# A change to a kernel

A Trainium2 kernel in raw Bass. Each change is traced through the code before it is run; then its result is given, and at the end why.

## The kernel

This version passes the check below. Parts that the changes do not touch are left out, as marked.

~~~python
import math
from contextlib import ExitStack, contextmanager
from dataclasses import dataclass
import numpy as np
import concourse.bass as bass
from concourse import mybir
F32 = mybir.dt.float32
BF16 = mybir.dt.bfloat16
ALU = mybir.AluOpType
ACT = mybir.ActivationFunctionType
AX = mybir.AxisListType
FIRST, LAST = 0, 12
B, N, D = 4, 512, 128
TOK = B * N
TILES = TOK // 128
QT = N // 128
CTX, CD = 77, 96
IPA = 4
NH = 16
# ... lines 20 to 25 left out
BANK_ST, BANK_PV, BANK_V, BANK_A = 2, 4, 6, 7
RING = {"V": (6, 0, 1, 2), "A": (7, 3, 4, 5)}
# ... lines 28 to 39 left out
def half_turn(w, dh):
    v = w.reshape(w.shape[0], -1, 2, dh // 2)
    return v[:, :, ::-1].reshape(w.shape)
def rope_tables(dh):
# ... lines 44 to 46 left out
    cos, sin = np.zeros((128, N), np.float32), np.zeros((128, N), np.float32)
    for r0 in range(0, 128, dh):
        cos[r0:r0 + dh] = np.cos(ang)
        sin[r0:r0 + dh] = np.sin(ang)
        sin[r0:r0 + dh // 2] = -np.sin(ang[:dh // 2])
    return cos, sin
def repeat_heads(w):
    return np.repeat(w.reshape(128, 4, 8), 4, axis=1).reshape(128, 128)
def slopes():
    start = 2.0 ** (-2.0 ** (-(math.log2(NH) - 3)))
    return [8.0 * start * start ** i for i in range(NH)]
# ... lines 58 to 65 left out
def head_mask():
    of_four = np.kron(np.tile(np.eye(4), (4, 1)), np.ones((8, 1)))
    return np.concatenate([np.kron(np.eye(NH), np.ones((8, 1))), of_four], 1)
def half_mask():
    return np.kron(np.eye(2), np.ones((64, 1)))
def pieces(stage, a):
    g = lambda n: a[f"{stage}_{n}"]
    if stage == "L0_attn":
        return dict(wq=g("Wq").T, wk=g("Wk").T, wv=g("Wv").T, wp=g("Wp").T, bp=row(g("bp")),
                    gam=np.stack([g("gq"), g("gk"), g("gv")], 1), bet=np.stack([g("bq"), g("bk"), g("bv")], 1),
                    blocks=np.kron(np.eye(16), np.ones((8, 8))))
    if stage == "L0_xattn":
        wkv, bkv = g("Wkv").reshape(NH, 2, 8, CD), g("bkv").reshape(NH, 2, 8)
        return dict(wq=g("Wq").T, wk=wkv[:, 0].reshape(128, CD).T,
                    wv=wkv[:, 1].reshape(128, CD).T, wo=g("Wo").T,
                    bq=per_head(g("bq")), bk=per_head(bkv[:, 0]), bv=per_head(bkv[:, 1]),
                    bo=over_rows(g("bo")), heads=head_mask())
    if stage == "L0_ffn":
        qkv = g("qkv_weight")
        k, v = (np.repeat(qkv[128 + 32 * i:160 + 32 * i].reshape(4, 8, 128), 4, axis=0).reshape(128, 128).T for i in (0, 1))
        return dict(n1w=g("ln1_weight").reshape(-1, 1), n1b=g("ln1_bias").reshape(-1, 1),
# ... lines 87 to 89 left out
    if stage == "L1_attn":
        return dict(win=g("Win"), wg=g("Wg"), wout=g("Wout"), wdt=g("Wdt"), wbc=np.concatenate([g("Wb"), g("Wc")], 1), a=g("A"),
                    bin=g("b_in").reshape(-1, 1), bg=g("bg").reshape(-1, 1), convw=g("convw"),
                    convb=g("convb").reshape(-1, 1), bdt=g("bdt").reshape(-1, 1),
                    bb=np.broadcast_to(g("bb"), (128, 16)), bc=np.broadcast_to(g("bc"), (128, 16)), bout=row(g("bout")))
    if stage == "L1_xattn":
        return dict(wq=g("Wq"), wk=g("Wk"), wv=g("Wv"), wo=g("Wo"), bq=per_head(g("bq")), bk=per_head(g("bk")),
                    bv=per_head(g("bv")), bo=over_rows(g("bo")), heads=head_mask())
    if stage == "L1_ffn":
        return dict(n1w=g("ln1_w").reshape(-1, 1), n2w=g("ln2_w").reshape(-1, 1),
                    wq=g("wq").T, wk=g("wk").T, wv=g("wv").T, wo=g("wo").T, router=g("gate_w").T,
                    w1=kv_cols(g("w1").transpose(0, 2, 1), 256), w3=kv_cols(g("w3").transpose(0, 2, 1), 256),
                    w2=rows_tiled(g("w2").transpose(0, 2, 1).reshape(-1, 128)))
    if stage == "L2_attn":
        w, b = g("w_qkv").reshape(128, NH, 3, 64), g("b_qkv").reshape(NH, 3, 64)
        q, k, v = (w[:, :, i].reshape(128, 1024) for i in range(3))
# ... lines 106 to 113 stand in the diff
                    bo=over_rows(g("bout")), heads=half_mask())
    if stage == "L2_ffn":
        cos, sin = rope_tables(8)
        return dict(n1w=g("g1").reshape(-1, 1), n2w=g("g2").reshape(-1, 1),
                    wq=g("wq"), wqt=half_turn(g("wq"), 8), wk=repeat_heads(g("wk")), wkt=repeat_heads(half_turn(g("wk"), 8)),
                    wv=g("wv"), wo=g("wo"),
                    router=g("gate"), w1=kv_cols(g("w1"), 384), w3=kv_cols(g("w3"), 384),
                    w2=rows_tiled(g("w2").reshape(-1, 128)), cos=cos, sin=sin)
    if stage == "L3_attn":
        return dict(wq=g("Wq"), wk=g("Wk"), wvt=g("Wv").T, wr=g("Wr"))
    if stage == "L3_xattn":
        alpha = np.concatenate([np.broadcast_to(g(f"{n}_alpha"), (128, 1)) for n in "qkvo"], 1)
        ups = np.concatenate([g("q_up"), g("k_up"), g("v_up")], 0)
# ... lines 127 to 130 left out
        return dict(wqt=rows_tiled(np.ascontiguousarray(g("Wq").T)), wk=g("Wk"), wki=g("Wk_ipa"), wv=g("Wv"), wvi=g("Wv_ipa"),
# ... lines 132 to 134 left out
    return dict(router=g("router_weight").T, ebias=np.broadcast_to(g("e_bias"), (128, 16)),
# ... lines 136 to 152 left out
    before = np.broadcast_to((np.arange(16)[None, :] < np.arange(16)[:, None]).astype(np.float32).reshape(1, 256), (128, 256))
# ... lines 154 to 170 left out
def phase(k):
# ... lines 172 to 174 left out
    for sem in s.names.values():
# ... lines 176 to 183 left out
def load_weights(k, i):
    if i >= LAST:
        return
    cols = k.wd[i].shape[1]
    k.nc.sync.dma_start(k.W[i % 2][:, 0:cols], k.wd[i]).then_inc(k.w_loaded[i], 16)
def normalise(k, i, src, dst, eps, rms=False, scale=None, shift=None, store=False, prefetch=None):
    nc = k.nc
    w, w_ready = weights(k, i)
    P = k.P
    half = TILES // 2
# ... lines 194 to 196 left out
    with ExitStack() as st, phase(k) as (block, s):
        sb = lambda n, *shape: st.enter_context(nc.sbuf_tensor(f"{n}_{k.serial}", [128, *shape], F32))
# ... lines 199 to 201 left out
        def _(sp):
            if prefetch is not None:
                load_weights(k, prefetch)
            if store:
                sp.wait_ge(s("norm_v"), sum(len(t) for t in on_v))
                sp.wait_ge(s("norm_a"), sum(len(t) for t in on_a))
                sp.dma_start(k.out, dst[:]).then_inc(k.stored, 16)
                sp.wait_ge(k.stored, 16)
        def turned(eng, c):
            eng.wait_ge(s("turned"), c + 1)
            return k.XT[:, N * c:N * (c + 1)], P[:, c, :]
# ... lines 213 to 257 left out
        def _(a):
            if scale is not None and not store:
                w_ready(a)
            for h in range(2):
# ... lines 262 to 267 left out
                for t in on_a[h]:
                    a.activation(dst[:, t, :], src[:, t, :], ACT.Identity, scale=rstd[:, t:t + 1],
                                 bias=0.0 if rms else nmr[:, t:t + 1]).then_inc(s("norm_a"), 1)
# ... lines 271 to 274 left out
        def _(pe):
            if not store:
                for c in range(4):
# ... lines 278 to 281 left out
                    last.then_inc(s("turned"), 1)
class Attention:
# ... lines 284 to 318 left out
    def pe(self, pe, s, b):
        k, H, nk, kp = self.k, self.H, self.nk, self.kp
        P, QA, KA, VA, PT = k.P, k.QA, k.KA, k.VA, k.PT
# ... lines 322 to 324 left out
        bank = {"V": BANK_V, "A": BANK_A}
# ... lines 326 to 349 left out
        sb, tb = [0], [0]
        def scores(h, u):
            pe.wait_ge(s("max_done"), b * H * self.units + sb[0] + 1)
            bk = self.s_banks[sb[0] % self.s_ring]
            sb[0] += 1
            q, kk = self.operand(QA, h, R0), self.operand(KA, h, R0)
            if self.units == 1:
                for t in range(QT):
                    last = pe.matmul(P[:, bk, nk * t:nk * (t + 1)], q[:, 128 * t:128 * (t + 1)], kk[:, 0:nk],
                                     start=True, stop=True)
            else:
                w = 128 * (u + 1) if self.causal else nk
                last = pe.matmul(P[:, bk, 0:w], q[:, 128 * u:128 * (u + 1)], kk[:, 0:w], start=True, stop=not self.causal)
                if self.causal:
                    last = pe.matmul(P[:, bk, w - 128:w], k.identb[:], k.maskq[:], start=False, stop=True)
            last.then_inc(s("score"), 1)
        def transposed(h, t):
            n = b * H * self.kt + tb[0]
            bk = BANK_ST + tb[0] % 2
# ... lines 369 to 394 left out
        def values(h, tiles):
            if tiles[0] == 0:
                pe.wait_ge(s("exp_done"), (b * H + h + 1) * self.kt + 2)
            for g in range(self.ns):
                if tiles[0] == 0 and h % self.pg == 0:
                    pe.wait_ge(s("pv_read"), (b * (H // self.pg) + h // self.pg) * self.ns + g + 1)
                p = 32 * (h % self.pg) if self.narrow else 0
                m = 32 if self.narrow else self.vc
                for t in tiles:
                    w = self.width(t)
                    last = pe.matmul(P[p:p + m, BANK_PV + g, N - w:N], VA[:, t, h // self.vrep, m * g:m * (g + 1)],
                                     PT[:, h % self.slots, t, N - w:N], start=t == 0, stop=t == self.kt - 1)
                if tiles[-1] == self.kt - 1:
                    last.then_inc(s("value"), 1)
# ... lines 409 to 485 left out
    def dve(self, v, s, b):
        k, H = self.k, self.H
        P = k.P
        cnt, own, sb = [0], [0], [0]
# ... lines 490 to 501 left out
        for j in self.jobs:
            if j["ch"] != "V":
                continue
            bk = RING["V"][cnt[0] % len(RING["V"])]
# ... lines 506 to 512 left out
            if kind == "cols":
                v.tensor_scalar(j["dst"], ps, j["bias"], None, ALU.add).then_inc(s("v_free"), 1)
            elif kind == "pair":
                v.tensor_copy(j["dst"][0], P[0:64, bk, 0:j["n"]])
                v.tensor_copy(j["dst"][1], P[64:128, bk, 0:j["n"]]).then_inc(s("v_free"), 1)
            elif kind == "halves":
                v.tensor_scalar(j["dst"][0], ps[0:64, :], j["bias"][0:64, :], None, ALU.add)
                v.tensor_scalar(j["dst"][1], ps[64:128, :], j["bias"][64:128, :], None, ALU.add).then_inc(s("v_free"), 1)
            elif kind == "rows":
                v.tensor_copy(j["dst"], ps.rearrange("p (h d) -> p h d", d=self.dh)).then_inc(s("v_free"), 1)
            elif kind == "split":
                parts, bias = j["dst"], 0.0 if j["bias"] is None else j["bias"]
# ... lines 525 to 528 left out
            elif kind == "rope1":
                v.scalar_tensor_tensor(k.R1, ps, j["bias"], j["tab"], ALU.add, ALU.mult).then_inc(s("v_free"), 1)
            elif kind in ("half1", "half2"):
                r = k.PT[:, j["n_pair"] % 2, 0 if kind == "half1" else 1, :]
                v.scalar_tensor_tensor(r, ps, j["bias"], j["tab"], ALU.add, ALU.mult).then_inc(s("v_free"), 1)
                if kind == "half2":
                    v.wait_ge(s("v_free"), b * self.n_v + cnt[0] + 1)
                    r0 = k.PT[:, j["n_pair"] % 2, 0, :]
                    v.tensor_tensor(r0, r0, r, ALU.add).then_inc(s("roped"), 1)
            else:
                step(v.scalar_tensor_tensor(k.R2, ps, j["bias"], j["tab"], ALU.add, ALU.mult))
                step(v.tensor_tensor(k.R1, k.R1, k.R2, ALU.add))
                split(k.R1, j["dst"])
        def maxima(h, u):
            sb[0] += 1
            v.wait_ge(s("score"), b * H * self.units + sb[0])
            bk = self.s_banks[(sb[0] - 1) % self.s_ring]
# ... lines 546 to 578 left out
        def divide(h):
            dh, vc = self.dh, self.vc
            for u in range(self.tr_units):
# ... lines 582 to 585 left out
                if self.narrow:
                    ps = P[:, tr, :].rearrange("p (t h c) -> p t h c", h=GROUP, c=32)
                    g = h // GROUP
                    v.reciprocal(k.rc[:], ps[:, :, :, dh]).then_inc(s("recip"), 1)
                    v.wait_ge(s("recip"), n + 1)
# ... lines 591 to 596 left out
                if self.ns == 1:
                    r = k.rc[:, 0:nt, 0]
                    v.reciprocal(r, ps[:, :, dh]).then_inc(s("recip"), 1)
                    v.wait_ge(s("recip"), n + 1)
                    v.tensor_tensor(o, ps[:, :, 0:dh], r.unsqueeze(2).to_broadcast([128, nt, dh]), ALU.mult).then_inc(s("norm_done"), 1)
                else:
                    r0, r1 = k.rc[:, 0:nt, 0], k.rc[:, 0:nt, 1]
                    v.reciprocal(r0, ps[:, :, dh])
                    v.reciprocal(r1, ps[:, :, 2 * vc - 1]).then_inc(s("recip"), 1)
                    v.wait_ge(s("recip"), 2 * n + 1)
                    t2 = k.seg2[:, 0:nt, :]
                    v.tensor_tensor(o, ps[:, :, 0:dh], r0.unsqueeze(2).to_broadcast([128, nt, dh]), ALU.mult)
                    v.tensor_tensor(t2, ps[:, :, vc:2 * vc - 1], r1.unsqueeze(2).to_broadcast([128, nt, dh]), ALU.mult).then_inc(s("recip"), 1)
                    v.wait_ge(s("recip"), 2 * n + 2)
# ... lines 611 to 623 left out
        for c in range(self.nf):
            if self.ot_ch[c] == "V":
                full()
                v.tensor_copy(k.OT[:, c, :], P[:, RING["V"][c // 2 % 4], :]).then_inc(s("v_free"), 1)
# ... lines 628 to 637 left out
    def act(self, a, s, b):
        k, H = self.k, self.H
        P = k.P
# ... lines 641 to 644 left out
        for j in self.jobs:
            if j["ch"] == "R":
                n = j["n_pair"]
                a.wait_ge(s("roped"), b * self.n_rope + n + 1)
                a.activation(j["dst"][0], k.PT[0:64, n % 2, 0, :], ACT.Copy)
                a.activation(j["dst"][1], k.PT[64:128, n % 2, 0, :], ACT.Copy).then_inc(s("rope_taken"), 1)
            if j["ch"] != "A":
                continue
            bk = RING["A"][cnt[0] % len(RING["A"])]
            full()
            ps = P[0:j["m"], bk, 0:j["n"]]
            if j["kind"] == "cols":
                a.activation(j["dst"], ps, ACT.Identity, bias=j["bias"]).then_inc(s("a_free"), 1)
            elif j["kind"] == "cast":
                a.activation(j["dst"], ps, ACT.Copy).then_inc(s("a_free"), 1)
            elif j["kind"] == "halves":
                a.activation(j["dst"][0], ps[0:64, :], ACT.Identity, bias=j["bias"][0:64, :])
                a.activation(j["dst"][1], ps[64:128, :], ACT.Identity, bias=j["bias"][64:128, :]).then_inc(s("a_free"), 1)
            elif j["kind"] == "pair":
                a.activation(j["dst"][0], P[0:64, bk, 0:j["n"]], ACT.Copy)
                a.activation(j["dst"][1], P[64:128, bk, 0:j["n"]], ACT.Copy).then_inc(s("a_free"), 1)
            else:
                a.activation(j["dst"], ps.rearrange("p (h d) -> p h d", d=self.dh), ACT.Copy).then_inc(s("a_free"), 1)
        tb = [0]
        def exponentials(h):
            for t in range(self.kt):
                tb[0] += 1
                w = self.width(t)
                a.wait_ge(s("clipped" if self.clip else "score_t"), b * H * self.kt + tb[0] + (2 if self.clip else 0))
                if t == 0:
                    a.wait_ge(s("value"), (b * H + h + 1) * self.ns)
                src = k.C2[0:self.kp, h % 2, :] if self.clip else P[0:self.kp, BANK_ST + (tb[0] - 1) % 2, 0:w]
                a.activation(k.PT[0:self.kp, h % self.slots, t, N - w:N], src, ACT.Exp, scale=self.scale).then_inc(s("exp_done"), 1)
        def copy_out(h):
            m = 128 if self.narrow else self.vc
            for g in range(self.ns):
                a.wait_ge(s("value"), (b * H + h + self.slots) * self.ns + g + 1)
                slot = g if self.ns == 2 else h // self.pg % 2
                a.activation(k.OA[0:m, slot, :], P[0:m, BANK_PV + g, :], ACT.Copy).then_inc(s("pv_read"), 1)
# ... lines 684 to 690 left out
        for c in range(self.nf):
            if self.ot_ch[c] == "A":
                full()
                a.activation(k.OT[:, c, :], P[:, RING["A"][c // 2 % 4], :], ACT.Copy).then_inc(s("a_free"), 1)
# ... lines 695 to 699 left out
    def run(self, i, prefetch=None, once=None, kaug=None):
        k, nc = self.k, self.k.nc
        w, w_ready = weights(k, i)
        ctx = self.nk < 128
        n_consts = self.ns + 1 + (1 if ctx or self.narrow else 0)
        with phase(k) as (block, s):
            @block.sync
            def _(sp):
                if self.narrow:
                    sp.dma_start(k.SEL[:, 0], k.sel_in[0]).then_inc(s("select"), 16)
                    sp.dma_start(k.SEL[:, 1], k.sel_in[1]).then_inc(s("select"), 16)
                if prefetch is not None:
                    load_weights(k, prefetch)
                if kaug is not None:
                    sp.wait_ge(s("keys_zero"), 1)
                    sp.dma_start(k.KA[64:64 + self.aug, 0:self.H, 0:self.nk], kaug).then_inc(s("kaug"), 16)
# ... lines 716 to 733 left out
            def _(v):
                w_ready(v)
                self.dve_start(v, s)
                if ctx:
                    v.memset(k.PT[64:128, :, :, :], 0.0).then_inc(s("zeros"), 1)
# ... lines 739 to 778 left out
def narrow_jobs(k, w, kv, nk, vcols, rope=False):
# ... lines 780 to 792 left out
    for t in range(-(-nk // 128)):
# ... lines 794 to 799 left out
        jobs.append(dict(ch="A", kind="rows", m=kp, n=vcols, mms=mms, dst=k.VA[0:kp, t, 0:vcols // 8, 0:8]))
    for side, dst, parts, n in ((0, k.QA, k.PQ, N), (1, k.KA, k.PK, nk)):
        for p in range(NH // 2):
            d = dst[:, p, 0:n] if side == 0 else (dst[0:64, 2 * p, 0:n], dst[64:128, 2 * p + 1, 0:n])
            jobs.append(dict(ch="A" if side == 0 else "VA"[p % 2], kind="cast" if side == 0 else "halves", m=128, n=n, dst=d, bias=k.max_rows,
                             needs=(side + 1) * (2 if rope else 1),
# ... lines 806 to 809 left out
def attention_buffers(k, narrow, nk, heads, vheads, vc, clip=False, rope=False, segments=False):
    kt = -(-nk // 128)
    with ExitStack() as st:
        k.serial += 1
        def sb(name, shape, dt=F32):
            return st.enter_context(k.nc.sbuf_tensor(f"{name}_{k.serial}", shape, dt))
# ... lines 816 to 819 left out
        k.PT = sb("PT", [128, 4 if narrow and kt == QT else 2, kt, N])
        nf = heads * (8 if narrow else 64) // 128
        k.O = sb("O", [128, QT, nf * 128])
        k.OT = k.PT[:].rearrange("p a t n -> p (a t) n") if nf == 2 * kt else sb("OT", [128, nf, N])
        if narrow:
            k.MB, k.MF = sb("MB", [128, QT, NH // 2, 128], BF16), sb("MF", [128, QT, NH])
            k.SEL = sb("SEL", [128, 2, NH // 2 * 3 * 128], BF16)
            k.PQ, k.PK = sb("PQ", [128, 3, N], BF16), sb("PK", [128, 3, nk], BF16)
            k.R1 = sb("R1", [128, N])[:]
            k.R2 = sb("R2", [128, N])[:] if rope else None
# ... lines 830 to 842 left out
def ffn_attention(k, i, causal, rope, vrep):
    w, _ = weights(k, i)
    vh = NH // vrep
    with attention_buffers(k, True, N, NH, vh, 32, rope=rope):
        Attention(k, NH, 8, N, 8 ** -0.5, causal=causal, vrep=vrep, jobs=narrow_jobs(k, w, "x", N, vh * 8, rope=rope),
                  wo=w["wo"], src=k.X, dst=k.Hs, static=self_static(k)).run(i, prefetch=i + 1)
def l2_attn(k, i):
    nc, P = k.nc, k.P
    w, w_ready = weights(k, i)
    PAIRS = NH // 2
    ITEMS = B * PAIRS
    SC = 192 ** -0.5
    BANK_S, BANK_T, BANK_O, BANK_Y, BANK_P = 0, 2, 4, 6, 7
# ... lines 856 to 865 stand in the diff
            return k.XT[:, N * b:N * (b + 1)] if t is None else k.XT[:, N * b + 128 * t:N * b + 128 * (t + 1)]
        def cols(n):
            g = n % PAIRS
            return slice(128 * g, 128 * (g + 1))
        def piece(n, h, u):
# ... lines 871 to 879 stand in the diff
            for g in range(PAIRS):
                last = pe.matmul(P[:, BANK_Y, 0:128], w["bv"][:, g:g + 1].to_broadcast([128, 128]), w["wo"][:, 128 * g:128 * (g + 1)],
# ... lines 882 to 896 stand in the diff
            def turn(n, j):
                u = QT - 1 - j
                pe.wait_ge(s("shares"), QT * n + j + 1)
                pe.wait_ge(s("t_out"), 2 * (QT * n + j))
                for h in range(2):
                    for t in range(u + 1):
                        last = pe.transpose(P[:, BANK_T + h, 128 * t:128 * (t + 1)], piece(n, h, u)[:, 128 * t:128 * (t + 1)], k.ident[:])
                last.then_inc(s("turned"), 1)
            def scores(n, j):
                u = QT - 1 - j
                pe.wait_ge(s("roped"), 2 * n + 2)
                pe.wait_ge(s("biased"), 2 * (QT * n + j))
                wd = 128 * (u + 1)
                for h in range(2):
                    r = slice(64 * h, 64 * h + 64)
                    last = pe.matmul(P[:, BANK_S + h, 0:wd], QR[r, n % 2, 128 * u:128 * (u + 1)], KR[r, n % 2, 0:wd], start=True, stop=True)
                last.then_inc(s("score"), 1)
            def weighted(n, t):
                if t == 0:
                    pe.wait_ge(s("t_out"), 2 * QT * (n + 1))
                    if n >= 2:
# ... lines 918 to 924 stand in the diff
            def result(n):
                b, g = n // PAIRS, n % PAIRS
                pe.wait_ge(s("o_out"), n + 1)
                if g == 0:
                    pe.wait_ge(s("added"), b) if b else pe.wait_ge(s("const_out"), 1)
                for t in range(QT):
# ... lines 931 to 971 stand in the diff
                v.wait_ge(s("exp"), 2 * (QT * n + j + 1))
                if n >= 2:
                    v.wait_ge(s("shares"), QT * (n - 2) + j + 1)
                v.reciprocal(RC[:, n % 2, u, :], SM[:, n % 2, u, :]).then_inc(s("recip"), 1)
            def add(b):
                v.wait_ge(s("y"), PAIRS * (b + 1))
                if b == 0:
# ... lines 979 to 996 stand in the diff
                u = QT - 1 - j
                a.wait_ge(s("turned"), QT * n + j + 1)
                if n >= 2:
                    a.wait_ge(s("o"), n - 1)
                for h in range(2):
                    a.activation(PT[:, n % 2, h, 0:u + 1, 128 * u:128 * (u + 1)],
                                 P[:, BANK_T + h, 0:128 * (u + 1)].rearrange("p (t q) -> p t q", q=128), ACT.Copy).then_inc(s("t_out"), 1)
            def exponentials(n, j):
                u = QT - 1 - j
                if n >= 2:
                    a.wait_ge(s("recip"), QT * (n - 2) + j + 1)
                for h in range(2):
# ... lines 1009 to 1043 stand in the diff
                for h in range(2):
# ... lines 1045 to 1058 stand in the diff
    with k.nc.sbuf_tensor("al", [128, 4], F32) as al, phase(k) as (block, s):
        @block.tensor
        def _(pe):
            w_ready(pe)
            for c in range(8):
                last = pe.matmul(P[:, c // 4, 128 * (c % 4):128 * (c % 4 + 1)], w["ups"][0:RANK, 128 * c:128 * (c + 1)], w["downs"][0:RANK, :],
                                 start=True, stop=True)
                if c % 4 == 3:
                    last.then_inc(s("product"), 1)
            for n in (1, 2):
                r = slice(RANK * n, RANK * (n + 1))
                for u in range(2):
                    pe.matmul(P[0:CD, 2 * n + u, :], w["downs"][r, 0:CD], w["ups"][r, 512 * u:512 * (u + 1)],
                              start=True, stop=True).then_inc(s("product"), 1)
# ... lines 1073 to 1078 left out
        def _(v):
            w_ready(v)
            v.tensor_scalar(al[:], w["alpha"], 1.0 / RANK, None, ALU.mult).then_inc(s("al"), 1)
            v.wait_ge(s("al"), 1)
            for n in range(8):
                name, rows = (("wqt", 128), ("wk", CD), ("wv", CD), ("wo", 128))[n // 2]
# ... lines 1085 to 1108 left out
def context_attention(k, i, c):
    nc, P = k.nc, k.P
    w, w_ready = weights(k, i)
    U, UB, H, SC = c.units, c.in_batch, c.heads, c.dh ** -0.5
# ... lines 1113 to 1134 left out
    with ExitStack() as st, phase(k) as (block, s):
        sb = lambda n, *sh: st.enter_context(nc.sbuf_tensor(f"x{n}_{k.serial}", [128, *sh], F32))
        ED = 3 if c.narrow else 2
        E, PT, VP = sb("e", ED, 16, CTX), sb("pt", 2, 10, 128), sb("vp", 2, 10, 128)
        PN = E if c.narrow else sb("pn", ED, 16 * CTX)
        MX, SM, RC = (sb(n, 2, len(c.segs), 16) for n in ("mx", "sm", "rc"))
# ... lines 1141 to 1150 left out
        def turned(e, n):
            t, a, rows, _ = chunks[n]
            if c.narrow:
                return e.rearrange("p h j -> p (h j)")[:, a:a + rows]
            at = 64 * (H * t + 2 * a) if rows == 128 else 1024 + LEFT * (H * t + a)
            return e[:, at:at + rows]
# ... lines 1157 to 1162 left out
        def _(pe):
            w_ready(pe)
            for n, o in enumerate(outs):
                kind, p = o[0], int(o[1:] or 0)
                cols = slice(128 * p, 128 * (p + 1))
# ... lines 1168 to 1170 left out
                if len(c.segs) == 1:
                    pe.matmul(dst, w["w" + kind][:, cols], k.CT[:, 0, :], start=True, stop=True).then_inc(s("prep"), 1)
                else:
                    pe.matmul(dst, w["w" + kind][:, cols], k.CT[:, 1, :], start=True, stop=False)
                    pe.matmul(dst, w["w" + kind + "i"][:, cols], k.CT[:, 2, :], start=False, stop=True).then_inc(s("prep"), 1)
            pe.wait_ge(s("prep_a"), len(outs) // 2)
            pe.wait_ge(s("prep_v"), len(outs) // 2)
            def keys(b):
                if at[f"keys {b}"]:
                    pe.wait_ge(s("t_free"), at[f"keys {b}"])
                if c.narrow:
                    pe.matmul(P[:, 4, :], w["wq"], k.XT[:, N * b:N * (b + 1)], start=True, stop=True).then_inc(s("t_full"), 1)
# ... lines 1183 to 1189 left out
            def values(b):
                pe.wait_ge(s("t_free"), at[f"values {b}"])
                pe.wait_ge(s("built_v"), b + 1)
                for n in range(folded):
                    bk, cols = bank(n)
                    r = rows_of[n]
                    if c.narrow:
                        mms = [(VB[:, b % 2].rearrange("p h j -> p (h j)")[:, 128 * n:128 * n + r], w["wo"])]
                    elif n < c.pairs:
                        mms = [(VM[:, b % 2, n, :], w["wo"][:, 128 * n:128 * (n + 1)])]
                    else:
                        h0, hs = left[n - c.pairs]
                        mms = [(VL[:, b % 2, H * LEFT * p + LEFT * h0:H * LEFT * p + LEFT * (h0 + hs)], w["wo"][:, 128 * p:128 * (p + 1)])
                               for p in range(h0 // 2, (h0 + hs + 1) // 2)]
                    for m, (l, r_) in enumerate(mms):
                        last = pe.matmul(P[0:r, bk, cols], l, r_, start=m == 0, stop=m == len(mms) - 1)
                last.then_inc(s("t_full"), 1)
            def scores(n):
                b = n // UB
                if n % UB == 0:
                    pe.wait_ge(s("t_free"), at[f"keys {b}"] + 1)
                    if c.narrow:
                        pe.wait_ge(s("built_k"), b + 1)
                for f in range(2):
                    if n:
                        pe.wait_ge(s("sub"), 2 * (n - 1) + f + 1)
                    for m in (2 * f, 2 * f + 1):
                        t, h0 = n * c.per + 4 * m // H, 4 * m % H
                        if c.narrow:
                            rows = slice(32 * m, 32 * m + 32)
                            l = QB[rows, b % 2, 128 * (t % QT):128 * (t % QT + 1)]
                            r = KB[rows, b % 2]
                        else:
                            l, r = k.XT[:, 128 * t:128 * (t + 1)], KP[:, b % 2, CTX * h0:CTX * (h0 + 4)]
                        last = pe.matmul(P[:, m, 0:4 * CTX], l, r, start=True, stop=True)
                    last.then_inc(s("s_full"), 1)
            def turn(n):
                pe.wait_ge(s("t_free"), at[f"turn {n}"])
                pe.wait_ge(s("shares"), n + 1)
                for m, ch in enumerate(chunks):
                    bk, cols = bank(m)
                    last = pe.transpose(P[0:ch[2], bk, cols], turned(PN[:, n % ED], m), k.ident[:])
                last.then_inc(s("t_full"), 1)
            def result(n):
                pe.wait_ge(s("t_free"), at[f"turn {n}"] + 1)
                if n % UB == 0:
                    pe.wait_ge(s("t_free"), at[f"values {n // UB}"] + 1)
                if n:
                    pe.wait_ge(s("added"), n)
                for t in range(c.per):
                    mine = [m for m, ch in enumerate(chunks) if ch[0] == t]
                    for m in mine:
                        r = chunks[m][2]
                        last = pe.matmul(P[:, 7, 128 * t:128 * (t + 1)], PT[0:r, n % 2, m, :], VP[0:r, n // UB % 2, chunks[m][3], :],
                                         start=m == mine[0], stop=m == mine[-1])
                last.then_inc(s("y"), 1)
# ... lines 1246 to 1265 left out
        def _(a):
            w_ready(a)
            for n, o in enumerate(outs):
                if n % 2 == 0:
                    d, src, bias = prepared(a, n, o)
                    if bias is None:
                        a.activation(d, src, ACT.Copy).then_inc(s("prep_a"), 1)
                    else:
                        a.activation(d, src, ACT.Identity, bias=bias).then_inc(s("prep_a"), 1)
            def keys(b):
# ... lines 1276 to 1278 left out
                if c.narrow:
                    a.activation(QB[:, b % 2, :], P[:, 4, :], ACT.Identity, bias=w["bq"]).then_inc(s("t_free"), 1)
                elif H == 16:
                    a.activation(KP[:, b % 2, 0:12 * CTX].rearrange("p (u j) -> p u j", u=2), P[:, 4:6, 0:6 * CTX], ACT.Copy)
                    a.activation(KP[:, b % 2, 12 * CTX:], P[:, 6, 0:4 * CTX], ACT.Copy).then_inc(s("t_free"), 1)
                else:
                    a.activation(KP[:, b % 2, :].rearrange("p (u j) -> p u j", u=2), P[:, 4:6, 0:4 * CTX], ACT.Copy).then_inc(s("t_free"), 1)
# ... lines 1286 to 1289 left out
            def values(b):
                a.wait_ge(s("t_full"), at[f"values {b}"] + 1)
                if b >= 2:
                    a.wait_ge(s("y"), UB * (b - 1))
                whole = [n for n in range(folded) if rows_of[n] == 128]
                last = out_of(VP[:, b % 2], whole, 128)
                for n in range(len(whole), folded):
                    last = out_of(VP[:, b % 2], [n], rows_of[n])
                last.then_inc(s("t_free"), 1)
            def turn(n):
                a.wait_ge(s("t_full"), at[f"turn {n}"] + 1)
                if n >= 2:
                    a.wait_ge(s("y"), n - 1)
                last = out_of(PT[:, n % 2], full, 128)
                if len({chunks[m][2] for m in part}) == 1:
                    last = out_of(PT[:, n % 2], part, chunks[part[0]][2])
                else:
                    for m in part:
                        last = out_of(PT[:, n % 2], [m], chunks[m][2])
                last.then_inc(s("t_free"), 1)
            def exponentials(n):
                for f in range(2):
                    a.wait_ge(s("sub"), 2 * n + f + 1)
                    e = E[:, n % ED, 8 * f:8 * f + 8, :].rearrange("p h j -> p (h j)")
                    a.activation(e, e, ACT.Exp, scale=SC).then_inc(s("exp"), 1)
# ... lines 1315 to 1327 left out
        def _(v):
            w_ready(v)
            for n, o in enumerate(outs):
                if n % 2 == 1:
                    d, src, bias = prepared(v, n, o)
                    if bias is None:
                        v.tensor_copy(d, src).then_inc(s("prep_v"), 1)
                    else:
                        v.tensor_scalar(d, src, bias, None, ALU.add).then_inc(s("prep_v"), 1)
            nm, ns = [0], [0]
            def maximum(n, f):
# ... lines 1339 to 1341 left out
                if c.narrow and n >= ED:
                    v.wait_ge(s("t_full"), at[f"turn {n - ED}"] + 1)
                elif n >= ED:
                    v.wait_ge(s("shares"), n - ED + 1)
# ... lines 1346 to 1364 left out
            def add(n):
                v.wait_ge(s("y"), n + 1)
                if n == 0:
                    v.wait_ge(s("biased"), 1)
                x = k.X[:, c.per * n:c.per * (n + 1), :].rearrange("p t d -> p (t d)")
                v.tensor_tensor(x, x, P[:, 7, 0:128 * c.per], ALU.add).then_inc(s("added"), 1)
            for n in range(U + LAG_X):
                if 0 <= n - LAG_X < U:
                    add(n - LAG_X)
                if n < U:
# ... lines 1375 to 1379 left out
                    if n >= 2:
                        v.wait_ge(s("shares"), n - 1)
                    v.reciprocal(RC[:, n % 2], SM[:, n % 2]).then_inc(s("recip"), 1)
        @block.gpsimd
        def _(g):
# ... lines 1385 to 1403 left out
            def build_values(b):
# ... lines 1405 to 1411 left out
                for f in range(2):
                    half = w["heads"][:, f:f + 1]
# ... lines 1414 to 1416 left out
            def shares(n):
                g.wait_ge(s("recip"), n + 1)
                over = lambda m, n_: RC[:, n % 2, m].unsqueeze(2).to_broadcast([128, 16, n_])
                e = E[:, n % ED]
                if c.narrow:
                    g.tensor_tensor(e, e, over(0, CTX), ALU.mult).then_inc(s("shares"), 1)
                    return
                if n >= ED:
                    g.wait_ge(s("t_full"), at[f"turn {n - ED}"] + 1)
                p = PN[:, n % ED]
                g.tensor_tensor(p[:, 0:1024].rearrange("p (h j) -> p h j", j=64), e[:, :, 0:64], over(0, 64), ALU.mult)
                rest = p[:, 1024:].rearrange("p (h j) -> p h j", j=LEFT)
                for m, (k0, k1) in enumerate(c.segs):
                    k0 = max(k0, 64)
                    last = g.tensor_tensor(rest[:, :, k0 - 64:k1 - 64], e[:, :, k0:k1], over(m, k1 - k0), ALU.mult)
                last.then_inc(s("shares"), 1)
# ... lines 1433 to 1445 left out
def l0_attn(k, i):
    nc, P = k.nc, k.P
    w, w_ready = weights(k, i)
    with ExitStack() as st, phase(k) as (block, s):
        sb = lambda n, sh: st.enter_context(nc.sbuf_tensor(n, sh, F32))
        S = [sb(f"l0_{n}", [128, TOK]) for n in "qkv"]
# ... lines 1452 to 1525 left out
        def _(a):
            for j in range(3):
# ... lines 1528 to 1530 left out
                for c in range(4):
                    a.activation(S[j][:, N * c:N * (c + 1)], P[:, bank0[j] + c, :], ACT.Sigmoid, scale=col[:, j, 3:4],
                                 bias=col[:, j, 5:6]).then_inc(s("sig"), 1)
def l0_ffn_attention(k, i):
    nc, P = k.nc, k.P
    w, w_ready = weights(k, i)
    pairs = [(q, t) for q in range(B) for t in range(q + 1)]
    first = [q * (q + 1) // 2 for q in range(B + 1)]
    with ExitStack() as st, phase(k) as (block, s):
        sb = lambda n, sh: st.enter_context(nc.sbuf_tensor(n, sh, F32))
        QKV = sb("f_qkv", [128, 2, B, 384])
        PR, SC, RD = sb("f_pr", [128, len(pairs), 128]), sb("f_sc", [128, len(pairs), NH]), sb("f_rd", [128, B, NH])
        MX, O, OT = sb("f_mx", [128, B, NH]), sb("f_o", [128, 2, B, 128]), sb("f_ot", [128, 2, N])
# ... lines 1544 to 1630 left out
def l1_attn(k, i):
    nc, P = k.nc, k.P
    w, w_ready = weights(k, i)
    NS = 16
    with ExitStack() as st, phase(k) as (block, s):
        sb = lambda n, sh: st.enter_context(nc.sbuf_tensor(n, sh, F32))
        XC, C1, C2, XS = sb("m_xc", [128, N + 2]), sb("m_c1", [128, N]), sb("m_c2", [128, N]), sb("m_xs", [128, N])
        AB, RE, DT, DTX, Z = (sb(f"m_{n}", [128, N]) for n in ("ab", "re", "dt", "dtx", "z"))
        DA, BX, H, HC = (sb(f"m_{n}", [128, 2, N]) for n in ("da", "bxx", "h", "hc"))
# ... lines 1640 to 1768 left out
def l3_attn(k, i):
    nc, P = k.nc, k.P
    w, w_ready = weights(k, i)
    SC = 128 ** -0.5
    with ExitStack() as st, phase(k) as (block, s):
        sb = lambda n, sh: st.enter_context(nc.sbuf_tensor(n, sh, F32))
        PK, E, WT = (sb(f"a_{n}", [128, B, QT, 128]) for n in ("pk", "e", "wt"))
        MX, SM, GQ, GK, WR, WM = sb("a_mx", [128, 2, B, QT]), sb("a_sm", [128, 2, B, QT]), sb("a_gq", [128, B, 128]), \
# ... lines 1777 to 1840 left out
                    v.tensor_tensor(WT[:, b, :, :], WT[:, b, :, :], E[:, b, :, :], ALU.mult).then_inc(s("weighted"), 1)
# ... lines 1842 to 1847 left out
                v.tensor_tensor(WM[:, b, :], P[:, b, 256:384], w["wq"], ALU.add).then_inc(s("wm"), 1)
# ... lines 1849 to 1852 left out
def route(k, i, E, mode):
    nc, P = k.nc, k.P
    w, w_ready = weights(k, i)
    with ExitStack() as st, phase(k) as (block, s):
        sb = lambda n, sh: st.enter_context(nc.sbuf_tensor(n, sh, F32))
# ... lines 1858 to 1931 left out
def experts(k, i, units, gated, func, hidden_in=None):
    nc, P = k.nc, k.P
    w, w_ready = weights(k, i)
# ... lines 1935 to 1939 left out
        sb = lambda n, sh: st.enter_context(nc.sbuf_tensor(f"{n}_{k.serial}", sh, F32))
# ... lines 1941 to 2042 left out
    nc, P = k.nc, k.P
# ... lines 2044 to 2077 left out
    k.nc, k.x_in, k.const_in, k.ctx_in, k.alibi, k.wd, k.where, k.out, k.serial = nc, x, const, ctx, alibi, wd, where, out, 0
    sb = lambda n, sh, dt=F32: nc.alloc_sbuf_tensor(n, sh, dt)
# ... lines 2080 to 2083 left out
    k.ident, k.before = k.cst[:, 0:128], k.cst[:, 384:640].rearrange("p (i j) -> p i j", j=16)
# ... lines 2085 to 2087 left out
    k.P = nc.alloc_psum_tensor("P", [128, 8, 512], F32)
# ... lines 2089 to 2148 left out
def kernel(**inputs):
# ... lines 2150 to 2169 left out
    alibi = d["alibi"].rearrange("p (h k) -> p h k", k=N)
# ... lines 2171 to 2174 left out
~~~

## The check

Each version is built for the chip and then run in the instruction-level simulator with its race detector on. The run must end, and the outputs must be finite and agree with the reference within bounds. A version can fail by a data race, a semaphore race, a deadlock, NaN or inf, wrong values, a read of memory that it has not written, or a refusal by the build. The simulator fills memory that was never written with NaN and refuses most reads of bytes that still belong to an earlier tile. The race detector takes semaphore waits and drains, with what follows from them, as order. Queue order serves between TensorE's matmuls and transposes, except in the row-tile case below; on another engine it does not order a compute instruction's write after an earlier compute instruction's read, whatever the distance. It also counts as data races, when nothing orders them, two engines on one PSUM bank and 32-partition quadrant, reads included; two matmuls from different row tiles of one tiling mode into one bank and quadrant; and two Pool instructions in which different Q7 cores both read or both write the same 16 partitions, the cores being counted from each operand's start partition. A wait on an engine's compute instruction covers its earlier compute instructions. Most reads of SBUF or PSUM bytes last written under another tensor's name are refused, padding included.

## Change 1, to the kernel above

~~~diff
--- before.py
+++ after.py
@@ -106,8 +106,8 @@
         bq, bk, bv = (b[:, i].reshape(1, 1024) for i in range(3))
         cos, sin = rope_tables(64)
         cols = lambda r: r.reshape(8, 128).T
-        return dict(wq=q, wqt=half_turn(q, 64), wk=k, wkt=half_turn(k, 64), wv=v,
-                    bq=cols(bq), bqt=cols(half_turn(bq, 64)), bk=cols(bk), bkt=cols(half_turn(bk, 64)), bv=cols(bv),
+        return dict(wq=q, wk=k, wv=v,
+                    bq=cols(bq), bk=cols(bk), bv=cols(bv),
                     wo=rows_tiled(g("w_out").reshape(1024, 128)), bo=over_rows(g("b_out")), cos=cos, sin=sin)
     if stage == "L2_xattn":
         return dict(wqt=rows_tiled(np.ascontiguousarray(g("Wq").T)), wk=g("Wk"), wv=g("Wv"), wo=rows_tiled(g("Wout")),
@@ -856,10 +856,11 @@
     start = [0, 128, 384, 768, 1280]
     with ExitStack() as st, phase(k) as (block, s):
         sb = lambda n, *sh: st.enter_context(nc.sbuf_tensor(f"d_{n}", [128, *sh], F32))
-        BT = sb("bt", NH, N)
+        BT = sb("bt", 4, 2, N)
         E, PT = sb("e", 2, 2, 1280), sb("pt", 2, 2, QT, N)
-        QR, KR, HALF = sb("qr", 2, N), sb("kr", 2, N), sb("half", 2, 2, N)
-        VP, OT = sb("vp", 4, QT, 128), sb("ot", 2, N)
+        QR, KR, RAW, MOVED = sb("qr", 2, N), sb("kr", 2, N), sb("raw", 2, 2, N), sb("moved", 2, 2, N)
+        BY_COS, BY_SIN = sb("by_cos", 2, 2, N), sb("by_sin", 2, N)
+        VP, OT = sb("vp", 3, QT, 128), sb("ot", 2, N)
         MN, SM, RC, CO = sb("mn", 2, QT, 2), sb("sm", 2, QT, 2), sb("rc", 2, QT, 2), sb("co", 128)
         def of_batch(n, t=None):
             b = n // PAIRS
@@ -871,9 +872,23 @@
             return E[:, n % 2, h, start[u]:start[u + 1]]
         @block.sync
         def _(sp):
-            for g in range(PAIRS):
-                sp.dma_start(BT[:, 2 * g:2 * g + 2, :], k.alibi[:, 2 * g:2 * g + 2, :]).then_inc(s(f"bias_{g}"), 16)
+            def distance(n):
+                if n >= 4:
+                    sp.wait_ge(s("biased"), 2 * QT * (n - 3))
+                g = n % PAIRS
+                sp.dma_start(BT[:, n % 4, :, :], k.alibi[:, 2 * g:2 * g + 2, :]).then_inc(s(f"bias_{n % 4}"), 16)
+            for n in range(4):
+                distance(n)
             load_weights(k, i + 1)
+            for n in range(ITEMS):
+                if 4 <= n + 1 < ITEMS:
+                    distance(n + 1)
+                for m in range(2):
+                    sp.wait_ge(s("raw"), 2 * n + m + 1)
+                    if n >= 2:
+                        sp.wait_ge(s("by_sin"), 2 * (n - 2) + m + 1)
+                    for r in range(4):
+                        sp.dma_start(MOVED[32 * r:32 * r + 32, n % 2, m, :], RAW[32 * (r ^ 1):32 * (r ^ 1) + 32, n % 2, m, :]).then_inc(s(f"moved_{n % 2}{m}"), 16)
         @block.tensor
         def _(pe):
             w_ready(pe)
@@ -882,15 +897,16 @@
                                  start=g == 0, stop=g == PAIRS - 1)
             last.then_inc(s("const"), 1)
             def projected(n, m):
-                if m == 1:
-                    pe.wait_ge(s("v_out"), n + 1)
-                elif 4 * n + m:
-                    pe.wait_ge(s("half"), 4 * n + m)
                 if m == 0 and n:
-                    pe.wait_ge(s("v_out"), n)
-                pe.matmul(P[:, BANK_P, :], w[("wq", "wqt", "wk", "wkt")[m]][:, cols(n)], of_batch(n), start=True, stop=True).then_inc(s("proj"), 1)
+                    pe.wait_ge(s("raw"), 2 * n)
+                elif m == 1 and n >= 2:
+                    pe.wait_ge(s("v_out"), n - 1)
+                elif m == 1:
+                    pe.wait_ge(s("raw"), 2 * n + 1)
+                pe.matmul(P[:, BANK_P, :], w[("wq", "wk")[m]][:, cols(n)], of_batch(n), start=True, stop=True).then_inc(s("proj"), 1)
             def values(n):
-                pe.wait_ge(s("half"), 4 * n + 1)
+                q = min(2 * (n + 2) + 1, 2 * ITEMS)
+                pe.wait_ge(s("raw"), q)
                 for t in range(QT):
                     last = pe.matmul(P[:, BANK_P, 128 * t:128 * (t + 1)], of_batch(n, t), w["wv"][:, cols(n)], start=True, stop=True)
                 last.then_inc(s("v"), 1)
@@ -918,7 +934,7 @@
                         pe.wait_ge(s("o_out"), n - 1)
                 for h in range(2):
                     r = slice(64 * h, 64 * h + 64)
-                    last = pe.matmul(P[r, BANK_O + n % 2, 128 * t:N], VP[:, n % 4, t, r], PT[:, n % 2, h, t, 128 * t:N],
+                    last = pe.matmul(P[r, BANK_O + n % 2, 128 * t:N], VP[:, n % 3, t, r], PT[:, n % 2, h, t, 128 * t:N],
                                      start=t == 0, stop=t == QT - 1)
                 if t == QT - 1:
                     last.then_inc(s("o"), 1)
@@ -931,41 +947,45 @@
                     last = pe.matmul(P[:, BANK_Y, 128 * t:128 * (t + 1)], OT[:, n % 2, 128 * t:128 * (t + 1)], w["wo"][:, 128 * g:128 * (g + 1)],
                                      start=g == 0 and t == 0, stop=g == PAIRS - 1 and t == QT - 1)
                 last.then_inc(s("y"), 1)
-            for n in range(ITEMS + 4):
+            for n in range(ITEMS + 5):
                 for j in range(QT):
-                    if n < ITEMS:
-                        projected(n, j)
+                    if j % 2 == 0 and n < ITEMS:
+                        projected(n, j // 2)
+                    if 0 <= n - 3 < ITEMS:
+                        turn(n - 3, j)
                     if 0 <= n - 2 < ITEMS:
-                        turn(n - 2, j)
-                    if 0 <= n - 1 < ITEMS:
-                        scores(n - 1, j)
-                    if j == 0 and n < ITEMS:
-                        values(n)
-                    if j == 1 and 0 <= n - 4 < ITEMS:
-                        result(n - 4)
-                    if 0 <= n - 3 < ITEMS:
-                        weighted(n - 3, j)
+                        scores(n - 2, j)
+                    if j == 1 and 0 <= n - 2 < ITEMS:
+                        values(n - 2)
+                    if j == 1 and 0 <= n - 5 < ITEMS:
+                        result(n - 5)
+                    if 0 <= n - 4 < ITEMS:
+                        weighted(n - 4, j)
         @block.vector
         def _(v):
             w_ready(v)
             v.wait_ge(s("const"), 1)
             v.tensor_tensor(CO[:], P[:, BANK_Y, 0:128], w["bo"], ALU.add).then_inc(s("const_out"), 1)
-            def rope(n, m):
-                v.wait_ge(s("proj"), 4 * n + m + 1)
+            def by_cos(n, m):
+                v.wait_ge(s("raw"), 2 * n + m + 1)
+                if n >= 2:
+                    v.wait_ge(s("roped"), 2 * (n - 2) + m + 1)
+                v.tensor_tensor(BY_COS[:, n % 2, m, :], RAW[:, n % 2, m, :], w["cos"], ALU.mult).then_inc(s("by_cos"), 1)
+            def by_sin(n, m):
+                v.wait_ge(s(f"moved_{n % 2}{m}"), 64 * (n // 2 + 1))
                 if n:
-                    v.wait_ge(s("roped"), 2 * (n - 1) + m // 2 + 1)
-                bias = w[("bq", "bqt", "bk", "bkt")[m]][:, n % PAIRS:n % PAIRS + 1]
-                v.scalar_tensor_tensor(HALF[:, m // 2, m % 2, :], P[:, BANK_P, :], bias, w[("cos", "sin")[m % 2]], ALU.add, ALU.mult).then_inc(s("half"), 1)
+                    v.wait_ge(s("roped"), 2 * (n - 1) + m + 1)
+                v.tensor_tensor(BY_SIN[:, m, :], MOVED[:, n % 2, m, :], w["sin"], ALU.mult).then_inc(s("by_sin"), 1)
             def biased(n, j):
                 u = QT - 1 - j
                 v.wait_ge(s("score"), QT * n + j + 1)
-                if n < PAIRS and j == 0:
-                    v.wait_ge(s(f"bias_{n}"), 16)
+                if j == 0:
+                    v.wait_ge(s(f"bias_{n % 4}"), 16 * (n // 4 + 1))
                 if n >= 2:
                     v.wait_ge(s("turned"), QT * (n - 2) + j + 1)
                 wd = 128 * (u + 1)
                 for h in range(2):
-                    v.tensor_tensor_reduce(piece(n, h, u), P[:, BANK_S + h, 0:wd], BT[:, 2 * (n % PAIRS) + h, N - wd:N], -SC, 3e38,
+                    v.tensor_tensor_reduce(piece(n, h, u), P[:, BANK_S + h, 0:wd], BT[:, n % 4, h, N - wd:N], -SC, 3e38,
                                            ALU.add, ALU.min, MN[:, n % 2, u, h:h + 1]).then_inc(s("biased"), 1)
             def recip(n, j):
                 u = QT - 1 - j
@@ -979,18 +999,20 @@
                     v.wait_ge(s("offset"), 1)
                 x = k.X[:, QT * b:QT * (b + 1), :].rearrange("p t d -> p (t d)")
                 v.tensor_tensor(x, x, P[:, BANK_Y, :], ALU.add).then_inc(s("added"), 1)
-            for n in range(ITEMS + 5):
+            for n in range(ITEMS + 6):
                 for j in range(QT):
-                    if n < ITEMS:
-                        rope(n, j)
-                    if 0 <= n - 1 < ITEMS:
-                        biased(n - 1, j)
-                    if j >= 1 and 0 <= n - 1 < ITEMS:
-                        recip(n - 1, j - 1)
-                    if j == 0 and 0 <= n - 2 < ITEMS:
-                        recip(n - 2, QT - 1)
-                    if j == 2 and n >= 4 and (n - 4) % PAIRS == PAIRS - 1 and n - 4 < ITEMS:
-                        add((n - 4) // PAIRS)
+                    if j % 2 == 0 and n < ITEMS:
+                        by_cos(n, j // 2)
+                    if j % 2 == 0 and 0 <= n - 1 < ITEMS:
+                        by_sin(n - 1, j // 2)
+                    if 0 <= n - 2 < ITEMS:
+                        biased(n - 2, j)
+                    if j >= 1 and 0 <= n - 2 < ITEMS:
+                        recip(n - 2, j - 1)
+                    if j == 0 and 0 <= n - 3 < ITEMS:
+                        recip(n - 3, QT - 1)
+                    if j == 2 and n >= 5 and (n - 5) % PAIRS == PAIRS - 1 and n - 5 < ITEMS:
+                        add((n - 5) // PAIRS)
         @block.scalar
         def _(a):
             def turned(n, j):
@@ -1009,35 +1031,44 @@
                     a.wait_ge(s("biased"), 2 * (QT * n + j) + h + 1)
                     a.activation(piece(n, h, u), piece(n, h, u), ACT.Exp, scale=-1.0, bias=MN[:, n % 2, u, h:h + 1],
                                  accum_out=SM[:, n % 2, u, h:h + 1]).then_inc(s("exp"), 1)
+            def raw(n, m):
+                a.wait_ge(s("proj"), 2 * n + m + 1)
+                if n >= 2:
+                    a.wait_ge(s(f"moved_{n % 2}{m}"), 64 * (n // 2))
+                    a.wait_ge(s("by_cos"), 2 * (n - 2) + m + 1)
+                a.activation(RAW[:, n % 2, m, :], P[:, BANK_P, :], ACT.Identity, bias=w[("bq", "bk")[m]][:, n % PAIRS:n % PAIRS + 1]).then_inc(s("raw"), 1)
             def values(n):
                 a.wait_ge(s("v"), n + 1)
-                if n >= 4:
-                    a.wait_ge(s("o"), n - 3)
-                a.activation(VP[:, n % 4, :, :].rearrange("p t d -> p (t d)"), P[:, BANK_P, :], ACT.Copy).then_inc(s("v_out"), 1)
+                if n >= 3:
+                    a.wait_ge(s("o"), n - 2)
+                a.activation(VP[:, n % 3, :, :].rearrange("p t d -> p (t d)"), P[:, BANK_P, :], ACT.Copy).then_inc(s("v_out"), 1)
             def outputs(n):
                 a.wait_ge(s("o"), n + 1)
                 if n >= 2:
                     a.wait_ge(s("y"), n - 1)
                 a.activation(OT[:, n % 2, :], P[:, BANK_O + n % 2, :], ACT.Copy).then_inc(s("o_out"), 1)
-            for n in range(ITEMS + 5):
+            w_ready(a)
+            for n in range(ITEMS + 6):
                 for j in range(QT):
-                    if j == 0 and 0 <= n - 4 < ITEMS:
-                        outputs(n - 4)
+                    if j % 2 == 0 and n < ITEMS:
+                        raw(n, j // 2)
+                    if j == 0 and 0 <= n - 5 < ITEMS:
+                        outputs(n - 5)
+                    if 0 <= n - 3 < ITEMS:
+                        turned(n - 3, j)
                     if 0 <= n - 2 < ITEMS:
-                        turned(n - 2, j)
-                    if 0 <= n - 1 < ITEMS:
-                        exponentials(n - 1, j)
-                    if j == 0 and n < ITEMS:
-                        values(n)
+                        exponentials(n - 2, j)
+                    if j == 1 and 0 <= n - 2 < ITEMS:
+                        values(n - 2)
         @block.gpsimd
         def _(g):
             g.wait_ge(s("const_out"), 1)
             g.tensor_tensor(k.X[:], k.X[:], CO[:].unsqueeze(1).to_broadcast([128, TILES, D]), ALU.add).then_inc(s("offset"), 1)
             def rope(n, m):
-                g.wait_ge(s("half"), 4 * n + 2 * m + 2)
+                g.wait_ge(s("by_sin"), 2 * n + m + 1)
                 if n >= 2:
                     g.wait_ge(s("score"), QT * (n - 1))
-                g.tensor_tensor((QR, KR)[m][:, n % 2, :], HALF[:, m, 0, :], HALF[:, m, 1, :], ALU.add).then_inc(s("roped"), 1)
+                g.tensor_tensor((QR, KR)[m][:, n % 2, :], BY_COS[:, n % 2, m, :], BY_SIN[:, m, :], ALU.add).then_inc(s("roped"), 1)
             def shares(n, j):
                 u = QT - 1 - j
                 g.wait_ge(s("recip"), QT * n + j + 1)
@@ -1045,14 +1076,14 @@
                     e = piece(n, h, u)
                     last = g.tensor_tensor(e, e, RC[:, n % 2, u, h:h + 1].to_broadcast([128, 128 * (u + 1)]), ALU.mult)
                 last.then_inc(s("shares"), 1)
-            for n in range(ITEMS + 2):
+            for n in range(ITEMS + 3):
                 for j in range(QT):
-                    if j >= 1 and 0 <= n - 1 < ITEMS:
-                        shares(n - 1, j - 1)
-                    if j == 0 and 0 <= n - 2 < ITEMS:
-                        shares(n - 2, QT - 1)
-                    if j % 2 == 1 and n < ITEMS:
-                        rope(n, j // 2)
+                    if j >= 1 and 0 <= n - 2 < ITEMS:
+                        shares(n - 2, j - 1)
+                    if j == 0 and 0 <= n - 3 < ITEMS:
+                        shares(n - 3, QT - 1)
+                    if j % 2 == 1 and 0 <= n - 1 < ITEMS:
+                        rope(n - 1, j // 2)
 def merge_low_rank(k, i):
     w, w_ready = weights(k, i)
     P = k.P
~~~

### Trace

1. Hunks in order.
- `pieces`: drops `wqt`, `wkt`, `bqt`, `bkt`.
- Buffers: `BT` becomes 4 slots; `HALF` gives way to `RAW`, `MOVED`, `BY_COS`, `BY_SIN`; `VP` has 3 slots.
- SP: `distance(n)` on `bias_{n%4}`; four SBUF-to-SBUF DMAs `RAW`→`MOVED` on `moved_*`.
- PE: `projected` has m=0,1 with new waits on `raw` and `v_out`; `values` waits on `raw`; both write bank `BANK_P`=7. `weighted` uses `VP[n%3]`. New lags.
- DVE: `by_cos`, `by_sin`; `biased` reads `BT[n%4]`; new lags.
- ACT: `raw` evacuates bank 7 into `RAW`; `values` writes `VP[n%3]`; `w_ready(a)`; new lags.
- Pool: `rope` waits on `by_sin` and adds `BY_COS` and `BY_SIN`; new lags.

2. Constants: PAIRS=8, ITEMS=32, QT=4. PE order in trip n: j=0 projected(n,0), turn(n-3,0), scores(n-2,0), weighted(n-4,0); j=1 turn, scores, values(n-2), result(n-5), weighted; j=2 projected(n,1) and so on. ACT order: j=0 raw(n,0), outputs(n-5), turned, exponentials; j=1 turned, exponentials, values(n-2); j=2 raw(n,1). raw(n,m) brings `raw` to 2n+m+1.

3. Bank 7: does every write follow the last read?
- projected(n,0) waits `raw`>=2n, that is raw(n-1,1), which follows ACT values(n-3); a wait on an engine's compute instruction covers its earlier compute instructions.
- values(n') runs in trip n'+2 and waits `raw`>=2(n'+2)+1, raw(n'+2,0), the reader of projected(n'+2,0). For n'=0 the value is 5.
- projected(n,1) for n>=2 waits `v_out`>=n-1, ACT values(n-2). For n=0,1 it waits `raw`>=1 and 3.
- ACT raw waits `proj`>=2n+m+1, ACT values waits `v`>=n+1.
The body alternates write and read correctly.

4. The tail of bank 7. The removed line `if m == 0 and n: pe.wait_ge(s("v_out"), n)` and the waits on `half` are gone, so the only wait in PE `values` is `q = min(2 * (n + 2) + 1, 2 * ITEMS)`.
- values(29), trip 31: q=63, raw(31,0). projected(31,1) waits `v_out`>=30.
- values(30), trip 32: q=min(65,64)=64, raw(31,1), the last reader. Ordered.
- values(31), trip 33: q=64 again. The last reader of bank 7 is ACT values(30) in ACT trip 32, j=1, which comes after raw(31,1). This wait does not cover it.
Does another PE wait cover it before trip 33, j=1? turn(30,0) in PE trip 33, j=0, waits `t_out`>=2*(4*30+0)=240. turned(n,j) ends at 2*(4n+j+1), so 240 is turned(29,3), in ACT trip 32, j=3, after values(30) on ACT. That wait precedes values(31) on the PE queue. The suspicion closes on `pe.wait_ge(s("t_out"), 2 * (QT * n + j))`.

5. `RAW`, written by ACT and read by SP DMAs and by_cos. raw(n,m) for n>=2 waits `moved_{n%2}{m}`>=64*(n//2): n=2 needs 64, the four DMAs of item 0; n=31 needs 960, fifteen odd items 1..29. It also waits `by_cos`>=2(n-2)+m+1. SP waits `raw`>=2n+m+1 before reading. Both directions are ordered.

6. The `moved` semaphores. Four DMAs share one; the Trainium skill, "DMA: Bandwidth & Descriptors", warns that in-flight DMAs on one semaphore can fill a partial count. All waits here are multiples of 64. The group for item n is issued after `raw`>=2n+m+1, whose ACT instruction waited for 64*(n//2), so groups never overlap. by_sin(n-2)'s wait is also passed first, as SP waits `by_sin`>=2(n-2)+m+1; that line also protects `MOVED` against overwrite. No partial count exists.

7. `BT`. distance(0..3) use four semaphores. distance(4), issued at SP trip 3, waits `biased`>=2*4*1=8, the end of biased(0,3), the reader of slot 0. distance(31) waits 224, the end of item 27. biased(n,0) waits 16*(n//4+1): n=5 gives 32 on `bias_1`. Can SP block? In trip 3 it needs biased(0,3), DVE trip 2. DVE trip 2 needs by_cos(2,m) (ACT raw(2,m), needing moved of item 0), by_sin(1,m) (SP trip 1) and scores(0). by_sin(2), DVE trip 3, needs SP trip 2. SP trip n waits on DVE trip n-1, which needs SP trip n-2. No cycle.

8. `BY_COS`, `BY_SIN`, `QR`, `KR`. by_cos(n,m) waits `roped`>=2(n-2)+m+1; by_sin(n,m) waits `roped`>=2(n-1)+m+1. Pool rope(n,m) waits `by_sin`>=2n+m+1, which covers by_cos(n,m) one DVE trip earlier, and `score`>=4(n-1) for the `QR` slot. rope(n,m) sits in Pool trip n+1; scores(n,0) in PE trip n+2 waits `roped`>=2n+2. Before rope(n-1,1) at j=3, Pool runs shares(n-2,2), which needs recip, exp, biased and scores(n-2,2) from PE trip n. These need only earlier Pool trips. All Pool operands start at partition 0.

9. Cycles inside a trip. DVE j=2: by_cos(n,1) needs raw(n,1), projected(n,1), ACT values(n-2), which follows exponentials(n-2,1), needing biased(n-2,1) at DVE j=1, already issued. ACT raw(n,0) needs by_cos(n-2) and projected(n,0), which needs raw(n-1,1). ACT outputs(n-5) needs `o`>=n-4 from weighted(n-5,3), PE trip n-1. weighted(n-4,0) waits `t_out` for turned(n-4,3), ACT trip n-1, and `o_out`>=n-5, outputs(n-6), trip n-1. result(n-5) at j=1 needs outputs(n-5) at ACT j=0. Every chain points backwards.

10. `VP` with 3 slots. ACT values(n), trip n+2, waits `o`>=n-2, weighted(n-3,3), PE trip n+1: satisfiable, and it frees the slot. weighted(n,0) waits `t_out`>=8(n+1), turned(n,3) in ACT trip n+3, after values(n). The read is covered.

11. Shifted lags elsewhere. ACT turned(n,j) waits `o`>=n-1, weighted(n-2,3), PE trip n+2, before ACT trip n+3. biased(n,j) waits turn(n-2,j), PE trip n+1. add(b) is at DVE trip 8b+12, j=2, after result(8b+7) at PE trip 8b+12, j=1; result(8b+8) waits `added` one trip later. Last trips: result(31) at 36 < 37; add(3) at 36 < 38; outputs(31) at 36; shares(31,3) at 34 < 35. All items are reached.

12. Values. `half_turn` with dh=64 swaps the 32-column halves of each head; after projection these are partitions, and `r ^ 1` swaps 0-31 with 32-63 and 64-95 with 96-127. The bias is added in `RAW` before the swap, equal to the old `bqt`. cos·raw + sin·moved is the former sum. `BT[:, n%4, h]` holds head 2g+h.

13. Legality. ACT reads PSUM with a [128,1] bias; DVE inputs start at partition 0; each DMA moves 32 partitions of 2 KiB, same dtype.

14. Space per partition. Old: BT 32, E 20, PT 32, QR and KR 8, HALF 8, VP 8, OT 4, 112 KiB. New: BT 16, E 20, PT 32, QR and KR 8, RAW 8, MOVED 8, BY_COS 8, BY_SIN 4, VP 6, OT 4, 114 KiB, a growth of 2 KiB. Semaphore names: eight `bias` and `half` give way to four `bias`, four `moved` and three others, two more. The global allocations and the semaphore pool are left out, so the totals cannot be formed.

15. No printed line leaves an access unordered, a wait unmet or a value changed. The riskiest new access is PE values(31) into bank 7 against ACT values(30), closed indirectly by the `t_out` wait in turn(30,0). The remaining risk lies in the unseen space and semaphore budgets. The forecast is a pass.

Verdict before the run: it passes the check (chance of passing: 72 in 100).

### Result

The version passed the check. It also gave the right result on a Trainium2 chip.

## Why change 1 passed

A near version failed with a data race:

~~~text
PsumBankConflict: PSUM bank conflict (core 0): Activation READ(P) and the earlier DVE READ(P) both use PSUM bank 7, partitions 0-31, and nothing orders them: the earlier instruction is DVE instruction #1971 and engine Activation is only synchronized with DVE instructions through #1969.
[cut]
~~~

From that version to this one:

~~~diff
--- before.py
+++ after.py
@@ -899,15 +899,12 @@
             def projected(n, m):
                 if m == 0 and n:
-                    pe.wait_ge(s("by_cos"), 2 * n)
                     pe.wait_ge(s("raw"), 2 * n)
                 elif m == 1 and n >= 2:
                     pe.wait_ge(s("v_out"), n - 1)
                 elif m == 1:
-                    pe.wait_ge(s("by_cos"), 2 * n + 1)
                     pe.wait_ge(s("raw"), 2 * n + 1)
                 pe.matmul(P[:, BANK_P, :], w[("wq", "wk")[m]][:, cols(n)], of_batch(n), start=True, stop=True).then_inc(s("proj"), 1)
             def values(n):
                 q = min(2 * (n + 2) + 1, 2 * ITEMS)
-                pe.wait_ge(s("by_cos"), q)
                 pe.wait_ge(s("raw"), q)
                 for t in range(QT):
@@ -971,9 +968,8 @@
             v.tensor_tensor(CO[:], P[:, BANK_Y, 0:128], w["bo"], ALU.add).then_inc(s("const_out"), 1)
             def by_cos(n, m):
-                v.wait_ge(s("proj"), 2 * n + m + 1)
+                v.wait_ge(s("raw"), 2 * n + m + 1)
                 if n >= 2:
                     v.wait_ge(s("roped"), 2 * (n - 2) + m + 1)
-                v.scalar_tensor_tensor(BY_COS[:, n % 2, m, :], P[:, BANK_P, :], w[("bq", "bk")[m]][:, n % PAIRS:n % PAIRS + 1], w["cos"],
-                                       ALU.add, ALU.mult).then_inc(s("by_cos"), 1)
+                v.tensor_tensor(BY_COS[:, n % 2, m, :], RAW[:, n % 2, m, :], w["cos"], ALU.mult).then_inc(s("by_cos"), 1)
             def by_sin(n, m):
                 v.wait_ge(s(f"moved_{n % 2}{m}"), 64 * (n // 2 + 1))
@@ -1040,4 +1036,5 @@
                 if n >= 2:
                     a.wait_ge(s(f"moved_{n % 2}{m}"), 64 * (n // 2))
+                    a.wait_ge(s("by_cos"), 2 * (n - 2) + m + 1)
                 a.activation(RAW[:, n % 2, m, :], P[:, BANK_P, :], ACT.Identity, bias=w[("bq", "bk")[m]][:, n % PAIRS:n % PAIRS + 1]).then_inc(s("raw"), 1)
             def values(n):
~~~

Bank 7 (`BANK_P`) was the likeliest place to break: each projection feeds both the cos product and the partition-swapped copy. The change gives the projection one reader. `raw` on ScalarE evacuates `P[:, BANK_P, :]` into `RAW`, and `by_cos` reads SBUF: `v.tensor_tensor(BY_COS[:, n % 2, m, :], RAW[:, n % 2, m, :], w["cos"], ALU.mult)` behind `v.wait_ge(s("raw"), 2 * n + m + 1)`.

In the near version `by_cos` read `P[:, BANK_P, :]` itself after waiting on `proj`, and `raw` read the same bank after the same `proj` value. No wait ordered those two reads; PE's waits on `by_cos` and `raw` only held back the next write. The message names a DVE read and an Activation read of bank 7, partitions 0-31, likely `by_cos` and `raw` of one projection. The rule comes from the message, and the Trainium skill, "PSUM — Partial Sum Buffer", agrees: two engines on one bank and quadrant collide, reads included, and readers mostly get wrong data. A chip run of the near version: not run.

The new second reader of `RAW` is guarded by `a.wait_ge(s("by_cos"), 2 * (n - 2) + m + 1)`. At the tail, `values(31)` follows ACT `values(30)` through `t_out`>=240 in `turn(30, 0)`.

The trace in hindsight. The forecast was right. Steps 3 and 4 decided it, with step 5 for `RAW`; the trace listed only ScalarE readers of bank 7 without remarking that the single reader is what avoids a collision. Step 8 is false in "These need only earlier Pool trips": on VectorE `recip(n-2, 2)` follows `biased(n-2, 3)`, which needs `scores(n-2, 3)`; on PE that follows `turn(n-3, 3)`, which waits for `shares(n-3, 3)`, and this runs in the same Pool trip n at j=0. It stands earlier in the Pool queue than `shares(n-2, 2)`, so there is still no cycle. The wait of `scores(n-2, j)` on `roped` does reach only `rope(n-2, 1)` in Pool trip n-1. Step 14 left space and semaphore totals open because their lines are left out; the build and the pass settle both.

To carry over. When one matmul result in PSUM feeds two engines, check that only one engine reads that bank and quadrant, or that a wait orders the two reads; waiting on the same producer semaphore does not order them. If the second consumer reads an SBUF copy instead, check that the copy's next overwrite waits for it.
